# A change to a kernel

A Trainium2 kernel in raw Bass. Each change is traced through the code before it is run; then its result is given, and at the end why.

## The inputs

From the reference program:

~~~python
kernel_name = 'mk_seq_postln_d1_jaxref_r8_635b28'
~~~

The reference program's inputs, by name, type and shape:

~~~text
L0_attn_hidden_states: float32 [4, 256, 512]
L0_attn_in_proj_w: float32 [18560, 512]
L0_attn_conv_w: float32 [10240, 1, 4]
L0_attn_conv_b: float32 [10240]
L0_attn_dt_bias: float32 [128]
L0_attn_A_log: float32 [128]
L0_attn_D: float32 [128]
L0_attn_norm_w: float32 [8192]
L0_attn_out_proj_w: float32 [512, 8192]
L0_ffn_gate_wq: int32 [1376, 512]
L0_ffn_gate_scale: float32 [1376]
L0_ffn_up_wq: int32 [1376, 512]
L0_ffn_up_scale: float32 [1376]
L0_ffn_down_wq: int32 [512, 1376]
L0_ffn_down_scale: float32 [512]
~~~

## The kernel

This version passes the check below. Parts that the changes do not touch are left out, as marked.

~~~python
from contextlib import ExitStack
import numpy as np
import concourse.bass as bass
from concourse import mybir
P = 128
F32, F32R, BF16, I32 = mybir.dt.float32, mybir.dt.float32r, mybir.dt.bfloat16, mybir.dt.int32
ALU = mybir.AluOpType
ACT = mybir.ActivationFunctionType
AX = mybir.AxisListType
BATCH, L, HID = 4, 256, 512
TOK = BATCH * L
NH, HD, NG, NST = 128, 64, 8, 128
DIN = NH * HD
TAPS = 4
EPS = 1e-5
KC = HID // P
TT = TOK // P
NBLK = DIN // P
GB = NBLK // NG
HALF = TOK // 2
SC = L + P
FFN = 1376
FB = -(-FFN // P)
LATE = 8
MASKED = -1.0e30
MG = 4
FIRST = 1
def seq_of(s):
    return 4 * s - 2
def build(nc, hid_t, hid_n, dt_pack, bc_pack, in_pack, out_pack, gu_pack, down_pack, ffn_scale,
          down_scale, s_const, v_const, causal, ident_in, out):
    g_scratch = nc.dram_tensor("g_scratch", [NG, P, BATCH * SC], F32).ap()
    cum_scratch = nc.dram_tensor("cum_scratch", [3, NH, TOK], BF16).ap()
    with ExitStack() as ctx:
        def sb(name, shape, dt=F32):
            return ctx.enter_context(nc.sbuf_tensor(name, shape, dt))
        def sem(name):
            return ctx.enter_context(nc.semaphore(name))
# ... lines 39 to 53 left out
        dt_relu, dt_e, dt_l, dt_t = (work[:, (3 + i) * TOK:(4 + i) * TOK] for i in range(4))
# ... lines 55 to 57 left out
        x_raw = acc[:, :, :].rearrange("p a b -> p (a b)").rearrange("p (k t) -> p k t", k=KC)
        dt_tok = sb("dt_tok", [P, TT, NH])
        g_sb = sb("g_sb", [P, BATCH, SC])
        s_sb = sb("s_sb", [P, 2, 2, 2, L], BF16)
        v_sb = sb("v_sb", [P, 2, 2, 2, L], BF16)
        xc = sb("xc", [P, 2, HALF])
        xs = sb("xs", [P, 2, TT, P])
        m_sb = sb("m_sb", [P, 4, SC])
        cum_parts = m_sb[:, :, :].rearrange("p a b -> p (a b)").bitcast(BF16).rearrange("p (n t) -> p n t", n=3)
        sq = sb("sq", [P, GB, P])
        dsc = sq[:, 0:HID // P, :].rearrange("p a b -> p (a b)")
        scan_ones = sq[:, 0:L // P, :].rearrange("p a b -> p (a b)")
        red = sb("red", [P, P])
        mask = sb("mask", [P, SC])
        ident = sb("ident", [P, P])
        ones = sb("ones", [P, 4])
# ... lines 74 to 76 left out
        ms = sb("ms", [P, TT])
# ... lines 78 to 83 left out
        ip = ctx.enter_context(nc.psum_tensor("ip", [P, 2, 512], F32))
        tr = ctx.enter_context(nc.psum_tensor("tr", [P, 2, 512], F32))
        df = ctx.enter_context(nc.psum_tensor("df", [P, 2, 512], F32))
        yp = ctx.enter_context(nc.psum_tensor("yp", [P, 2, 512], F32))
        SS = 448
        x_in, c_in, acc_in, g_in = [sem(f"x_in{c}") for c in range(KC)], sem("c_in"), sem("acc_in"), sem("g_in")
        raw_in = [sem("raw_in_even"), sem("raw_in_odd")]
        wo_in = [sem("wo_in_even"), sem("wo_in_odd")]
        sv_in = [sem("sv_in0"), sem("sv_in1")]
        g_stored = [sem("g_stored_even"), sem("g_stored_odd")]
        cum_stored, out_stored = sem("cum_stored"), sem("out_stored")
        pool_const, x_hi_done, x_lo_done = sem("pool_const"), sem("x_hi_done"), sem("x_lo_done")
        w_hi_done, w_lo_done, prm_done = sem("w_hi_done"), sem("w_lo_done"), sem("prm_done")
        wo_scaled = sem("wo_scaled")
        wo_hi_done, wo_lo_done = sem("wo_hi_done"), sem("wo_lo_done")
        ip_done, ip_free = sem("ip_done"), sem("ip_free")
        dt_pool = sem("dt_pool")
        dt_act, dt_dve, dt_ready, parts_done = sem("dt_act"), sem("dt_dve"), sem("dt_ready"), sem("parts_done")
        tap0_done, conv_done, tanh_done, silu_done = sem("tap0_done"), sem("conv_done"), sem("tanh_done"), sem("silu_done")
        gtanh_done = sem("gtanh_done")
        g_mm, g_evac, g_masked = sem("g_mm"), sem("g_evac"), sem("g_masked")
        tr_done, tr_free = sem("tr_done"), sem("tr_free")
        diff_done, exp_done, m_done, diag_done = sem("diff_done"), sem("exp_done"), sem("m_done"), sem("diag_done")
        y_free, y_mul = sem("y_free"), sem("y_mul")
        yhi_done, ylo_done, yt_used = sem("yhi_done"), sem("ylo_done"), sem("yt_used")
        sq_done, red_done, ss_done, ms_done, inv_done = (sem(n) for n in ("sq_done", "red_done", "ss_done", "ms_done", "inv_done"))
# ... lines 110 to 118 left out
        def late_down(n):
            return x_hi[:, n - LATE, 0:HID], x_lo[:, n - LATE, 0:HID]
        block = ctx.enter_context(nc.Block())
        def r(ap):
            return ap.bitcast(F32R)
        def bc_bank(j):
            return (ip if j < 2 else yp)[:, j % 2, :]
        def bc_act(par):
            return x_act if par else g_act
        def chunk_tile(c):
            return c // 2, 4 * (c % 2)
        @block.sync
        def _(sp):
# ... lines 132 to 134 left out
            sp.dma_start(w_raw[:, 1, :], bc_pack[0]).then_inc(raw_in[1], 16)
            sp.dma_start(dtp[:, :], dt_pack[:, HID:HID + 2]).then_inc(c_in, 16)
            sp.dma_start(mask[:, :], causal).then_inc(c_in, 16)
            sp.dma_start(ident[:, :], ident_in).then_inc(c_in, 16)
            sp.dma_start(fsc[:, :, :], ffn_scale).then_inc(c_in, 16)
            for q in range(2):
                sp.dma_start(s_sb[:, q, :, :, :], s_const).then_inc(c_in, 16)
                sp.dma_start(v_sb[:, q, :, :, :], v_const).then_inc(c_in, 16)
            def raw_free(s):
                sp.wait_ge(w_lo_done, s - 1)
                sp.wait_ge(prm_done, s - 1)
            def load_bc(s, par):
                raw_free(s)
                sp.dma_start(w_raw[:, par, :], bc_pack[s - 1]).then_inc(raw_in[par], 16)
            def load_in(k, par):
                raw_free(k + 9)
                sp.dma_start(w_raw[:, par, 0:1029], in_pack[k]).then_inc(raw_in[par], 16)
            def store_g(g, par):
                sp.wait_ge(g_masked, g * 4 + 4)
                sp.dma_start(g_scratch[g], g_stage[:, par, :, :]).then_inc(g_stored[par], 16)
# ... lines 155 to 167 left out
            sp.wait_ge(g_stored[0], 16 * 3)
            sp.dma_start(g_sb[:, :, :], g_scratch[0]).then_inc(g_in, 16)
            def load_out(k, par):
                sp.wait_ge(y_free, k * 2)
                sp.wait_ge(wo_lo_done, k * 2)
                sp.dma_start(wo_raw[:, par, :], out_pack[k]).then_inc(wo_in[par], 16)
            def load_sv(k, q):
                rows = cum_scratch[:, :, :].rearrange("n (k h) (q t) -> k q n h t", h=2, q=2)[k, q]
                sp.dma_start(v_sb[0:3, q, :, :, :], rows).then_inc(sv_in[q], 16)
                sp.dma_start(s_sb[3:6, q, :, :, :], rows).then_inc(sv_in[q], 16)
            sp.dma_start(wo_raw[:, 0, :], out_pack[0]).then_inc(wo_in[0], 16)
            sp.wait_ge(parts_done, 3)
            sp.dma_start(cum_scratch.rearrange("n h t -> h n t"), cum_parts[:, :, :]).then_inc(cum_stored, 16)
            sp.wait_ge(cum_stored, 16)
            sp.wait_ge(c_in, 16 * 8)
            load_sv(0, 0)
            load_sv(0, 1)
            store_g(6, 0)
            store_g(7, 1)
            for par in range(2):
                sp.wait_ge(g_stored[par], 16 * NG // 2)
            def one(k, par, ahead=2):
                if ahead >= 2:
                    load_in(k + 2, 1 - par)
                if ahead >= 1:
                    load_out(k + 1, 1 - par)
                    for q in range(2):
                        sp.wait_ge(diff_done, k * 8 + 4 * (q + 1))
                        load_sv(k + 1, q)
            with sp.Fori(0, NG - 1) as g:
                with sp.Fori(0, GB // 2) as pair:
                    for par in range(2):
                        one(g * GB + pair * 2 + par, par)
                sp.wait_ge(m_done, (g + 1) * (8 * GB))
                sp.dma_start(g_sb[:, :, :], g_scratch[g + 1]).then_inc(g_in, 16)
            with sp.Fori(0, GB // 2 - 1) as pair:
                for par in range(2):
# ... lines 205 to 235 left out
            def store_out(t):
                sp.wait_ge(normed, t + (TT + 1))
                sp.dma_start(out[:, t, :], acc[:, t, :]).then_inc(out_stored, 16)
# ... lines 239 to 255 left out
            def inverse_std(n):
                t = n % TT
                pool.wait_ge(ln_var, n + 1)
                pool.tensor_tensor(std_inv[:, t:t + 1], var[:, t:t + 1], neg_half[:, t:t + 1],
                                   ALU.pow).then_inc(ln_inv, 1)
# ... lines 261 to 310 left out
            def one(k, par, kk, g, ahead=True):
                pool.wait_ge(wo_hi_done, k + 1)
                pool.tensor_tensor(r(wo_lo[:, bass.ds(kk, 1), :]), wo_raw[:, par, 0:HID].unsqueeze(1),
                                   wo_hi[:, bass.ds(kk, 1), :], ALU.subtract).then_inc(wo_lo_done, 2)
                if ahead:
                    split_lo(k + 11, 1 - par, 1024, 5)
                gated(k, 0, par, kk, g)
                gated(k, 1, par, kk, g)
# ... lines 319 to 332 left out
                inverse_std(n)
        @block.scalar
        def _(act):
            act.sem_inc(exp_done, 2)
            act.sem_inc(g_evac, 2)
            act.sem_inc(fg_evac, FIRST)
            act.wait_ge(raw_in[0], 16)
# ... lines 340 to 343 left out
            def split_hi(s, par):
                act.wait_ge(raw_in[par], (s - par) * 8 + 16)
                act.wait_ge(ip_done, (s - 2) * 4 + 2)
                act.copy(r(w_hi[:, par, :]), w_raw[:, par, 0:1024]).then_inc(w_hi_done, 1)
            act.wait_ge(raw_in[1], 16)
            act.copy(r(w_hi[:, 1, :]), w_raw[:, 1, 0:1024]).then_inc(w_hi_done, 1)
            act.wait_ge(c_in, 16 * 8)
            act.activation(rate[:, :], dtp[:, 1:2], ACT.Exp).then_inc(dt_act, 1)
            for q in range(2):
                act.wait_ge(ip_done, q + 1)
                act.activation(dt_e[:, q * HALF:(q + 1) * HALF], ip[:, q, :], ACT.Abs,
                               bias=dtp[:, 0:1]).then_inc(dt_act, 1)
            act.wait_ge(dt_act, 3)
            act.activation(dt_e[:, :], dt_e[:, :], ACT.Exp, scale=-1.0).then_inc(dt_act, 1)
            def tap0(seq, c, bank, buf, col, par):
# ... lines 359 to 362 left out
            def tanh(seq, buf, dst):
                act.wait_ge(ip_free, seq + 1)
                act.activation(dst, xc[:, buf, :], ACT.Tanh).then_inc(tanh_done, 1)
# ... lines 366 to 370 left out
            def conv_bc(s, par, stage=0):
                for j in range(1, 5):
                    if stage and 2 <= j < 4:
                        stage_g(s - 2, par, j - 2, first=(stage == 1))
                    if j < 4:
                        tap0(s * 4 + (j - 2), s * 4 + (j - 4), bc_bank(j), j % 2, 5 * (j // 2), par)
                    else:
                        act.wait_ge(prm_done, s + 2)
                        tap0(s * 4 + 2, s * 4, bc_bank(0), 0, 0, 1 - par)
                    i = j - 1
                    tanh(s * 4 + (i - 2), i % 2, bc_act(par)[:, i // 2, (i % 2) * HALF:(i % 2 + 1) * HALF])
                split_hi(s + 2, par)
                if stage:
                    stage_g(s - 2, par, 2)
                    stage_g(s - 2, par, 3)
# ... lines 386 to 397 left out
            def gate_tanh(k, q, par):
                act.wait_ge(ip_done, k * 4 + (37 + q))
                act.activation(g_act[:, par, q * HALF:(q + 1) * HALF], ip[:, q, :], ACT.Tanh,
                               scale=0.5).then_inc(gtanh_done, 1)
            def x_tap0(k, q, par):
                tap0(k * 4 + (34 + q), k * 2 + (32 + q), ip[:, q, :], q, 0, 1 - par)
            def x_tanh(k, q, par):
                tanh(k * 4 + (34 + q), q, x_act[:, par, q * HALF:(q + 1) * HALF])
# ... lines 406 to 412 left out
            gate_tanh(0, 0, 0)
            gate_tanh(0, 1, 0)
            def decay(k, b, heads=(0, 1)):
                act.wait_ge(diag_done, k * 4 + (b + 1))
                for h in heads:
                    u = 2 * b + h
                    act.wait_ge(diff_done, k * 8 + (u + 1))
                    act.activation(m_sb[:, u % 4, :], df[:, u % 2, 0:SC], ACT.Exp).then_inc(exp_done, 1)
            def y_hi(g, c):
                t, b0 = chunk_tile(c)
                act.wait_ge(y_mul, g * (2 * GB) + (2 * GB + (t >= TT // 2)))
                act.wait_ge(yt_used if c % 2 == 0 else out_done, g * TT + (t + 1))
                act.copy(r(yt_hi[:, c % 2, :, :]), y_sb[:, b0:b0 + 4, t * P:(t + 1) * P]).then_inc(yhi_done, 1)
            def one(k, par, kk, g, ahead=2, last=False):
                nxt = 1 - par
                decay(k, 0)
                act.wait_ge(wo_in[par], (k - par) * 8 + 16)
                act.activation(wo_raw[:, par, 0:HID], wo_raw[:, par, 0:HID], ACT.Copy,
                               scale=wo_raw[:, par, HID:HID + 1]).then_inc(wo_scaled, 1)
                if ahead:
                    act.wait_ge(prm_done, k + 11)
                    x_tap0(k + 1, 0, nxt)
                decay(k, 1)
                act.wait_ge(wo_scaled, k + 1)
                act.wait_ge(out_done, g * TT + 1)
                act.copy(r(wo_hi[:, bass.ds(kk, 1), :]), wo_raw[:, par, 0:HID].unsqueeze(1)).then_inc(wo_hi_done, 1)
                if ahead:
                    act.wait_ge(y_mul, k * 2 + 1)
                    x_tap0(k + 1, 1, nxt)
                    x_tanh(k + 1, 0, nxt)
                decay(k, 2)
                if ahead == 2:
                    split_hi(k + 11, nxt)
                if ahead:
                    gate_tanh(k + 1, 0, nxt)
                decay(k, 3, heads=(0,))
                if ahead:
                    x_tanh(k + 1, 1, nxt)
                decay(k, 3, heads=(1,))
                if last:
                    y_hi(g, 0)
                    y_hi(g, 1)
                if ahead:
                    gate_tanh(k + 1, 1, nxt)
            def burst(g, final=False):
                def square(t):
                    act.wait_ge(red_done, g * TT + (t + 1))
                    act.activation(sq[:, :, :], y_sb[:, :, t * P:(t + 1) * P], ACT.Square).then_inc(sq_done, 1)
                square(0)
                if final:
                    gu_hi(0, 0)
                    gu_hi(1, 1)
                for t in range(TT):
                    if t + 1 < TT:
                        y_hi(g, 2 * t + 2)
                        square(t + 1)
                        y_hi(g, 2 * t + 3)
                    if final and t >= 2:
                        turned_hi(t - 2)
            def gu_hi(n, par):
# ... lines 473 to 475 left out
                else:
                    act.wait_ge(fu_done, n * 2 - 2)
                act.copy(r(w_hi[:, par, :]), w_raw[:, par, 0:1024].bitcast(I32)).then_inc(f_hi, 1)
            def turned_hi(t):
                act.wait_ge(xt_done, t + 1)
                act.copy(r(x_hi[:, :, t * P:(t + 1) * P]),
                         tr[:, t % 2, :].rearrange("p (k t) -> p k t", k=KC)).then_inc(xt_hi, 1)
            with act.Fori(0, NG - 1) as g:
                with act.Fori(0, GB // 2 - 1) as pair:
                    for par in range(2):
                        one(g * GB + pair * 2 + par, par, pair * 2 + par, g)
# ... lines 487 to 543 left out
        @block.vector
        def _(dve):
            dve.sem_inc(silu_done, 2)
            dve.sem_inc(y_free, 2)
            dve.sem_inc(out_free, 2)
            dve.sem_inc(ylo_done, FIRST)
            dve.sem_inc(ms_done, FIRST)
            dve.sem_inc(red_done, FIRST)
            dve.sem_inc(fh_done, FIRST)
            for c in range(KC):
                dve.wait_ge(x_hi_done, c + 1)
                dve.tensor_tensor(r(x_lo[:, c, :]), x_raw[:, c, :], x_hi[:, c, :], ALU.subtract).then_inc(x_lo_done, 1)
            dve.wait_ge(c_in, 16 * 8)
            for q in range(2):
                dve.wait_ge(ip_done, q + 1)
                dve.wait_ge(dt_act, q + 2)
                dve.tensor_scalar(dt_relu[:, q * HALF:(q + 1) * HALF], ip[:, q, :], dtp[:, 0:1], 0.0,
                                  ALU.add, ALU.max).then_inc(ip_free, 1)
            def tap(c, s, bank, buf, col, par):
                o = xc[:, buf, :].rearrange("p (b t) -> p b t", b=2)
                i = bank.rearrange("p (b t) -> p b t", b=2)
                if s == 1:
                    dve.wait_ge(tap0_done, c + 1)
                else:
                    dve.wait_ge(conv_done, c * 2 + (s - 1))
                dve.scalar_tensor_tensor(o[:, :, s:], i[:, :, :L - s], prm[:, par, col + 3 - s:col + 4 - s],
                                         o[:, :, s:], ALU.mult,
                                         ALU.add).then_inc(conv_done if s < TAPS - 1 else ip_free, 1)
# ... lines 572 to 574 left out
            def last_silu(s, par):
                silu(s * 4 - 1, 1, bc_act(par)[:, 1, HALF:TOK])
            def conv_bc(s, par, first=False, reciprocals=False):
                for j in range(4):
                    if reciprocals:
                        if j == 0:
                            dve.wait_ge(dt_dve, 3)
                        o = dt_t[:, j * L:(j + 1) * L]
                        dve.reciprocal(o, o).then_inc(dt_dve, 1)
                    tap(s * 4 + (j - 4), 1, bc_bank(j), j % 2, 5 * (j // 2), par)
                    if j >= 1:
                        i = j - 1
                        silu(s * 4 + (i - 4), i % 2, bc_act(par)[:, i // 2, (i % 2) * HALF:(i % 2 + 1) * HALF])
                    elif not first:
                        last_silu(s - 1, 1 - par)
                    for back in (2, 3):
                        tap(s * 4 + (j - 4), back, bc_bank(j), j % 2, 5 * (j // 2), par)
# ... lines 592 to 604 left out
            dve.wait_ge(dt_pool, 3)
            dve.wait_ge(pool_const, 2)
            for b in range(BATCH):
                dve.tensor_tensor_scan(dt_e[:, b * L:(b + 1) * L], scan_ones, dt_t[:, b * L:(b + 1) * L], 0.0,
                                       ALU.mult, ALU.add).then_inc(dt_dve, 1)
            dve.wait_ge(dt_dve, 11)
            dve.tensor_copy(cum_parts[:, 0, :], dt_e[:, :]).then_inc(parts_done, 1)
            dve.wait_ge(parts_done, 1)
            dve.tensor_tensor(dt_e[:, :], dt_e[:, :], cum_parts[:, 0, :], ALU.subtract).then_inc(dt_dve, 1)
            dve.wait_ge(dt_dve, 12)
            dve.tensor_copy(cum_parts[:, 1, :], dt_e[:, :]).then_inc(parts_done, 1)
            dve.wait_ge(parts_done, 2)
            dve.tensor_tensor(cum_parts[:, 2, :], dt_e[:, :], cum_parts[:, 1, :], ALU.subtract).then_inc(parts_done, 1)
            conv_bc(8, 0)
            def x_tap(k, q, s, par):
                tap(k * 2 + (32 + q), s, ip[:, q, :], q, 0, 1 - par)
            def x_silu(k, q, par):
                silu(k * 2 + (32 + q), q, x_act[:, par, q * HALF:(q + 1) * HALF])
            def gate(k, q, par):
                dve.wait_ge(gtanh_done, k * 2 + (q + 1))
                o = g_act[:, par, q * HALF:(q + 1) * HALF]
                dve.scalar_tensor_tensor(o, o, 1.0, ip[:, q, :], ALU.add, ALU.mult).then_inc(ip_free, 1)
            def x_times_dt(k, q, par):
                dve.wait_ge(tr_done, k * 2 + (3 + q))
                o = xs[:, par, 4 * q:4 * q + 4, :].rearrange("p t (h d) -> p t h d", h=2)
                i = tr[:, q, :].rearrange("p (t h d) -> p t h d", t=4, h=2)
                d = dt_tok[:, 4 * q:4 * q + 4, bass.ds(k * 2, 2)].unsqueeze(3).broadcast_to([P, 4, 2, HD])
                dve.tensor_tensor(o, i, d, ALU.mult).then_inc(tr_free, 1)
            for q in range(2):
                dve.wait_ge(tr_done, q + 1)
                dve.tensor_copy(dt_tok[:, 4 * q:4 * q + 4, :],
                                tr[:, q, :].rearrange("p (t h) -> p t h", t=4)).then_inc(tr_free, 1)
# ... lines 637 to 644 left out
            x_silu(0, 1, 0)
            gate(0, 0, 0)
            gate(0, 1, 0)
            dve.wait_ge(tr_free, 2)
            x_times_dt(0, 0, 0)
            x_times_dt(0, 1, 0)
            def score(k, b, h):
                u = 2 * b + h
                dve.wait_ge(exp_done, k * 8 + (u + 3))
                dve.scalar_tensor_tensor(m_sb[:, u % 4, :], m_sb[:, u % 4, :], 1.0, g_sb[:, b, :],
                                         ALU.min, ALU.mult).then_inc(m_done, 1)
            def y_skip(k, q, par):
                x = x_act[:, par, q * HALF:(q + 1) * HALF]
                dve.wait_ge(diag_done, k * 4 + (2 * q + 4))
                dve.scalar_tensor_tensor(x, x, wo_raw[:, par, HID + 1:HID + 2], yp[:, q, :],
                                         ALU.mult, ALU.add).then_inc(y_free, 1)
            def one(k, par, g, ahead=True, last=False):
                nxt = 1 - par
                dve.wait_ge(g_in, g * 16 + 16)
                score(k, 0, 0)
                score(k, 0, 1)
                for b in (1, 2):
                    if ahead:
                        x_tap(k + 1, b - 1, 1, nxt)
                        if b == 2:
                            x_silu(k + 1, 0, nxt)
                    score(k, b, 0)
                    if ahead:
                        x_tap(k + 1, b - 1, 2, nxt)
                    score(k, b, 1)
                    if ahead:
                        x_tap(k + 1, b - 1, 3, nxt)
                if ahead:
                    x_times_dt(k + 1, 0, nxt)
                score(k, 3, 0)
                dve.wait_ge(wo_in[par], (k - par) * 8 + 16)
                if last:
                    y_skip(k, 0, par)
                if ahead:
                    x_silu(k + 1, 1, nxt)
                score(k, 3, 1)
                if ahead:
                    gate(k + 1, 0, nxt)
                if not last:
                    y_skip(k, 0, par)
                    gate(k + 1, 1, nxt)
                    x_times_dt(k + 1, 1, nxt)
                    y_skip(k, 1, par)
            def burst(g, final=False):
                def rest(c):
                    t, b0 = chunk_tile(c)
                    dve.wait_ge(yhi_done, g * (2 * TT) + (c + 1))
                    dve.tensor_tensor(r(yt_lo[:, c % 2, :, :]), y_sb[:, b0:b0 + 4, t * P:(t + 1) * P],
                                      yt_hi[:, c % 2, :, :], ALU.subtract).then_inc(ylo_done, 1)
                def sum_squares(t):
                    dve.wait_ge(sq_done, g * TT + (t + 1))
                    dve.wait_ge(ss_done, g * TT + (t + 1))
                    dve.tensor_reduce(red[:, :], sq[:, :, :].rearrange("p k t -> p t k"), AX.X,
                                      ALU.add).then_inc(red_done, 1)
                rest(0)
                rest(1)
                if not final:
                    gate(g * GB + GB, 1, 0)
                sum_squares(0)
                if not final:
                    x_times_dt(g * GB + GB, 1, 0)
                y_skip(g * GB + (GB - 1), 1, 1)
                if final:
                    gu_lo(0, 0)
                    gu_lo(1, 1)
                for t in range(TT):
                    dve.wait_ge(ss_done, g * TT + (t + 2))
                    dve.tensor_scalar(ms[:, t:t + 1], df[:, 0, SS + t:SS + t + 1], 1.0 / (GB * P), 4 * EPS,
                                      ALU.mult, ALU.add).then_inc(ms_done, 1)
                    if t + 1 < TT:
                        rest(2 * t + 2)
                        sum_squares(t + 1)
                    dve.wait_ge(out_done, g * TT + (t + 2))
                    dve.wait_ge(inv_done, g * TT + (t + 1))
                    dve.scalar_tensor_tensor(acc[:, t, :], ip[:, t % 2, :], inv[:, t:t + 1], acc[:, t, :],
                                             ALU.mult, ALU.add).then_inc(out_free, 1)
                    if t + 1 < TT:
                        rest(2 * t + 3)
                    if final:
                        dve.wait_ge(out_free, (NG - 1) * TT + (t + 3))
                        moments(t)
                        if t >= 2:
                            turned_lo(t - 2)
                        normalize(t)
# ... lines 734 to 750 left out
            def gu_lo(n, par):
                dve.wait_ge(f_hi, n + 1)
                dve.tensor_tensor(r(w_lo[:, par, :]), w_raw[:, par, 0:1024].bitcast(I32), w_hi[:, par, :],
                                  ALU.subtract).then_inc(f_lo, 1)
# ... lines 755 to 831 left out
        def _(pe):
# ... lines 833 to 881 left out
            def step(g, par, of):
                of(g + 2, par, 0)
                of(g + 2, par, 1)
                group_scores(g, par, 0)
                of(g + 2, par, 2)
                group_scores(g, par, 1)
                of(g + 2, par, 3)
                group_scores(g, par, 2)
                group_scores(g, par, 3)
            with pe.Fori(0, NG // 2 - 1) as pair:
                for par in range(2):
                    step(pair * 2 + par, par, bc_unit)
            step(NG - 2, 0, bc_unit)
            pe.wait_ge(c_in, 16 * 8)
            pe.wait_ge(dt_ready, 1)
            for q in range(2):
                for t in range(4):
                    last = pe.transpose(tr[:, q, t * P:(t + 1) * P], dt_l[:, (4 * q + t) * P:(4 * q + t + 1) * P], ident[:, :])
                last.then_inc(tr_done, 1)
            step(NG - 1, 1, unit)
            def turn(k, q, par):
                pe.wait_ge(silu_done, k * 2 + (35 + q))
                pe.wait_ge(tr_free, k * 2 + (1 + q))
                for t in range(4):
                    last = pe.transpose(tr[:, q, t * P:(t + 1) * P], x_act[:, par, (4 * q + t) * P:(4 * q + t + 1) * P],
                                        ident[:, :])
                last.then_inc(tr_done, 1)
            turn(0, 0, 0)
            turn(0, 1, 0)
            pe.wait_ge(g_evac, 2 + NG * BATCH)
            def differences(k, b):
                if b % 2 == 0:
                    pe.wait_ge(sv_in[b // 2], k * 32 + 32)
                for h in range(2):
                    u = 2 * b + h
                    pe.wait_ge(exp_done, k * 8 + (u + 1))
                    s, v = s_sb[:, b // 2, h, b % 2, :], v_sb[:, b // 2, h, b % 2, :]
                    pe.matmul(df[:, u % 2, 0:L], s[:, 0:P], v, start=True, stop=True)
                    pe.matmul(df[:, u % 2, L:SC], s[:, P:L], v[:, P:L], start=True, stop=True).then_inc(diff_done, 1)
            def scan(k, b, par):
                q, o = b // 2, (b % 2) * L
                if b % 2 == 0:
                    pe.wait_ge(tr_free, k * 2 + (3 + q))
                    pe.wait_ge(y_free, k * 2 + (q + 1))
                pe.wait_ge(m_done, k * 8 + (2 * b + 2))
                for j in range(2):
                    for h in range(2):
                        cols = slice(0, L) if j == 0 else slice(L, SC)
                        last = pe.matmul(yp[h * HD:(h + 1) * HD, q, o + j * P:o + L],
                                         xs[:, par, 2 * b + j, h * HD:(h + 1) * HD],
                                         m_sb[:, (2 * b + h) % 4, cols], start=(j == 0), stop=(j == 1),
                                         skip_group_check=True)
                last.then_inc(diag_done, 1)
            def one(k, par, g, ahead=True):
                pe.wait_ge(ms_done, g * TT + 1)
                for b in range(BATCH):
                    differences(k, b)
                    if b < 2:
                        pe.wait_ge(out_free, g * TT + (b + 1))
                    if b > 0:
                        scan(k, b - 1, par)
                    if ahead:
                        unit(k + 10, par, b)
                        if b >= 2:
                            turn(k + 1, b - 2, 1 - par)
                scan(k, BATCH - 1, par)
# ... lines 948 to 954 left out
            def burst(g, read, final=False):
                pe.wait_ge(wo_lo_done, g * (2 * GB) + (2 * GB + 2))
                for c in range(2 * TT):
                    t, b0 = chunk_tile(c)
                    if c == 0:
                        pe.wait_ge(ip_free, read if final else read - 1)
                        pe.wait_ge(yhi_done, g * (2 * TT) + 1)
                    elif c == 2 and not final:
                        pe.wait_ge(ip_free, read)
                    if c > 0:
                        pe.wait_ge(ylo_done, g * (2 * TT) + (c + 2))
                    if c % 2 == 0 and t >= 2:
                        pe.wait_ge(out_free, g * TT + (t + 1))
                    if c % 2 == 1:
                        pe.wait_ge(red_done, g * TT + (t + 2))
                        pe.wait_ge(ms_done, g * TT + (t + 1))
                        pe.matmul(df[:, 0, SS + t:SS + t + 1], red[:, :], ones[:, 0:1], start=True,
                                  stop=True).then_inc(ss_done, 1)
                    parts = [(i, n) for n in range(3) for i in range(4)] if c == 0 else [(i, n) for i in range(4) for n in range(3)]
                    for i, n in parts:
                        if c == 0 and (i, n) == (0, 2):
                            pe.wait_ge(ylo_done, g * (2 * TT) + 2)
                        y, w = ((yt_hi, wo_hi), (yt_hi, wo_lo), (yt_lo, wo_hi))[n]
                        last = pe.matmul(ip[:, t % 2, :], r(y[:, c % 2, i, :]), r(w[:, b0 + i, :]),
                                         start=(c % 2 == 0 and (i, n) == (0, 0)), stop=(c % 2 == 1 and (i, n) == (3, 2)))
                    last.then_inc(yt_used if c % 2 == 0 else out_done, 1)
                    if final and c % 2 == 1 and t >= 1:
                        turn_normed(t - 1)
# ... lines 983 to 1018 left out
            def down(t, half):
                pe.wait_ge(fo_free, t + 1)
                for c in range(3):
                    nb = min(4, FB - 4 * c)
                    par = (3 * half + c) % 2
                    pe.wait_ge(h_lo, t * 3 + (c + 1))
                    pe.wait_ge(fd_lo, LATE if c < 2 else FB)
                    for i in range(nb):
                        blk = 4 * c + i
                        for n in range(3):
                            y = yt_hi if n < 2 else yt_lo
                            w = (wo_lo if n == 1 else wo_hi)[:, blk, :] if blk < LATE else late_down(blk)[n % 2]
                            last = pe.matmul(ip[:, half, :], r(y[:, par, i, :]), r(w), start=(blk == 0 and n == 0),
                                             stop=(blk == FB - 1 and n == 2))
                    if c < 2:
                        last.then_inc(h_used, 1)
                last.then_inc(fo_done, 1)
            with pe.Fori(0, TT // 2) as pair:
                for half in range(2):
                    down(pair * 2 + half, half)
def _difference_rows():
    s = np.zeros((P, L), np.float32)
    v = np.zeros((P, L), np.float32)
    s[0:3] = 1.0
    v[3:6] = -1.0
    for half in range(2):
        for n in range(P // MG):
            row = 32 * (1 + half) + n
            s[row, half * P + n * MG:half * P + (n + 1) * MG] = 1.0
            v[row, half * P:half * P + n * MG] = MASKED
    return s, v
def kernel(**inputs):
    import numpy as _np
    import concourse.bacc as _bacc
# ... lines 1053 to 1067 left out
    def padded(x):
        return _np.concatenate([x, _np.zeros((FB * P - FFN,) + x.shape[1:], x.dtype)], 0)
    def turned(x):
        return padded(x).reshape(FB, P, KC, P).transpose(0, 3, 2, 1).reshape(FB, P, HID)
    gu_pack = _np.concatenate([turned(a["L0_ffn_gate_wq"]), turned(a["L0_ffn_up_wq"])], 2)
    down_pack = padded(a["L0_ffn_down_wq"].T).reshape(FB, P, HID)
    scales = _np.stack([padded(a["L0_ffn_gate_scale"]).reshape(FB, P), padded(a["L0_ffn_up_scale"]).reshape(FB, P)])
    s_rows, v_rows = _difference_rows()
    bf16 = _np.dtype("bfloat16")
    tri = _np.triu(_np.ones((P, P), _np.float32))
    arrays = {
        "hid_t": hid.T.reshape(KC, P, TOK).transpose(1, 0, 2),
        "hid_n": hid.reshape(TT, P, HID).transpose(1, 0, 2),
        "dt_pack": dt_pack, "bc_pack": bc_pack, "in_pack": in_pack, "out_pack": out_pack,
        "gu_pack": gu_pack, "down_pack": down_pack,
        "ffn_scale": scales.transpose(2, 0, 1),
        "down_scale": a["L0_ffn_down_scale"][None, :],
        "s_const": _np.tile(s_rows, (1, 4)).astype(bf16).reshape(P, 2, 2, L),
        "v_const": _np.tile(v_rows, (1, 4)).astype(bf16).reshape(P, 2, 2, L),
        "causal": _np.concatenate([tri, _np.ones((P, P), _np.float32), tri], 1),
        "ident_in": _np.eye(P, dtype=_np.float32),
    }
    nc = _bacc.Bacc("TRN2", target_bir_lowering=False, num_devices=1)
    args = []
    for name in arrays:
        arrays[name] = _np.ascontiguousarray(arrays[name])
        args.append(nc.dram_tensor(name, arrays[name].shape, _mybir.dt.from_np(arrays[name].dtype),
                                   kind="ExternalInput").ap())
    args.append(nc.dram_tensor("out", (P, TT, HID), _mybir.dt.float32, kind="ExternalOutput").ap())
# ... lines 1097 to 1101 left out
~~~

## The check

Each version is built for the chip and then run in the instruction-level simulator with its race detector on. The run must end, and the outputs must be finite and agree with the reference within bounds. A version can fail by a data race, a semaphore race, a deadlock, NaN or inf, wrong values, a read of memory that it has not written, or a refusal by the build. The simulator fills memory that was never written with NaN and refuses most reads of bytes that still belong to an earlier tile.

## Change 1, to the kernel above

~~~diff
--- before.py
+++ after.py
@@ -22,15 +22,13 @@
 FFN = 1376
 FB = -(-FFN // P)
 LATE = 8
-MASKED = -1.0e30
-MG = 4
 FIRST = 1
 def seq_of(s):
     return 4 * s - 2
 def build(nc, hid_t, hid_n, dt_pack, bc_pack, in_pack, out_pack, gu_pack, down_pack, ffn_scale,
-          down_scale, s_const, v_const, causal, ident_in, out):
+          down_scale, causal, ident_in, out):
     g_scratch = nc.dram_tensor("g_scratch", [NG, P, BATCH * SC], F32).ap()
-    cum_scratch = nc.dram_tensor("cum_scratch", [3, NH, TOK], BF16).ap()
+    cum_scratch = nc.dram_tensor("cum_scratch", [NH, TOK], F32).ap()
     with ExitStack() as ctx:
         def sb(name, shape, dt=F32):
             return ctx.enter_context(nc.sbuf_tensor(name, shape, dt))
@@ -58,13 +56,12 @@
         x_raw = acc[:, :, :].rearrange("p a b -> p (a b)").rearrange("p (k t) -> p k t", k=KC)
         dt_tok = sb("dt_tok", [P, TT, NH])
         g_sb = sb("g_sb", [P, BATCH, SC])
-        s_sb = sb("s_sb", [P, 2, 2, 2, L], BF16)
-        v_sb = sb("v_sb", [P, 2, 2, 2, L], BF16)
+        cum_i = sb("cum_i", [P, 2, 2, HALF])
+        neg_cum_j = sb("neg_cum_j", [P, TT, NH])
         xc = sb("xc", [P, 2, HALF])
         xs = sb("xs", [P, 2, TT, P])
         m_sb = sb("m_sb", [P, 4, SC])
-        cum_parts = m_sb[:, :, :].rearrange("p a b -> p (a b)").bitcast(BF16).rearrange("p (n t) -> p n t", n=3)
-        sq = sb("sq", [P, GB, P])
+        sq = xs[:, 1, :, :]
         dsc = sq[:, 0:HID // P, :].rearrange("p a b -> p (a b)")
         scan_ones = sq[:, 0:L // P, :].rearrange("p a b -> p (a b)")
         red = sb("red", [P, P])
@@ -89,7 +86,7 @@
         x_in, c_in, acc_in, g_in = [sem(f"x_in{c}") for c in range(KC)], sem("c_in"), sem("acc_in"), sem("g_in")
         raw_in = [sem("raw_in_even"), sem("raw_in_odd")]
         wo_in = [sem("wo_in_even"), sem("wo_in_odd")]
-        sv_in = [sem("sv_in0"), sem("sv_in1")]
+        cum_in = [sem("cum_in0"), sem("cum_in1")]
         g_stored = [sem("g_stored_even"), sem("g_stored_odd")]
         cum_stored, out_stored = sem("cum_stored"), sem("out_stored")
         pool_const, x_hi_done, x_lo_done = sem("pool_const"), sem("x_hi_done"), sem("x_lo_done")
@@ -98,12 +95,12 @@
         wo_hi_done, wo_lo_done = sem("wo_hi_done"), sem("wo_lo_done")
         ip_done, ip_free = sem("ip_done"), sem("ip_free")
         dt_pool = sem("dt_pool")
-        dt_act, dt_dve, dt_ready, parts_done = sem("dt_act"), sem("dt_dve"), sem("dt_ready"), sem("parts_done")
+        dt_act, dt_dve, dt_ready = sem("dt_act"), sem("dt_dve"), sem("dt_ready")
         tap0_done, conv_done, tanh_done, silu_done = sem("tap0_done"), sem("conv_done"), sem("tanh_done"), sem("silu_done")
         gtanh_done = sem("gtanh_done")
         g_mm, g_evac, g_masked = sem("g_mm"), sem("g_evac"), sem("g_masked")
         tr_done, tr_free = sem("tr_done"), sem("tr_free")
-        diff_done, exp_done, m_done, diag_done = sem("diff_done"), sem("exp_done"), sem("m_done"), sem("diag_done")
+        exp_done, m_done, diag_done = sem("exp_done"), sem("m_done"), sem("diag_done")
         y_free, y_mul = sem("y_free"), sem("y_mul")
         yhi_done, ylo_done, yt_used = sem("yhi_done"), sem("ylo_done"), sem("yt_used")
         sq_done, red_done, ss_done, ms_done, inv_done = (sem(n) for n in ("sq_done", "red_done", "ss_done", "ms_done", "inv_done"))
@@ -137,9 +134,6 @@
             sp.dma_start(mask[:, :], causal).then_inc(c_in, 16)
             sp.dma_start(ident[:, :], ident_in).then_inc(c_in, 16)
             sp.dma_start(fsc[:, :, :], ffn_scale).then_inc(c_in, 16)
-            for q in range(2):
-                sp.dma_start(s_sb[:, q, :, :, :], s_const).then_inc(c_in, 16)
-                sp.dma_start(v_sb[:, q, :, :, :], v_const).then_inc(c_in, 16)
             def raw_free(s):
                 sp.wait_ge(w_lo_done, s - 1)
                 sp.wait_ge(prm_done, s - 1)
@@ -171,17 +165,15 @@
                 sp.wait_ge(y_free, k * 2)
                 sp.wait_ge(wo_lo_done, k * 2)
                 sp.dma_start(wo_raw[:, par, :], out_pack[k]).then_inc(wo_in[par], 16)
-            def load_sv(k, q):
-                rows = cum_scratch[:, :, :].rearrange("n (k h) (q t) -> k q n h t", h=2, q=2)[k, q]
-                sp.dma_start(v_sb[0:3, q, :, :, :], rows).then_inc(sv_in[q], 16)
-                sp.dma_start(s_sb[3:6, q, :, :, :], rows).then_inc(sv_in[q], 16)
+            def load_cum(k, q):
+                rows = cum_scratch.rearrange("(k h) (q t) -> k q h t", h=2, q=2)[k, q]
+                sp.dma_start(cum_i[:, q, :, :], rows.unsqueeze(0).broadcast_to([P, 2, HALF])).then_inc(cum_in[q], 16)
             sp.dma_start(wo_raw[:, 0, :], out_pack[0]).then_inc(wo_in[0], 16)
-            sp.wait_ge(parts_done, 3)
-            sp.dma_start(cum_scratch.rearrange("n h t -> h n t"), cum_parts[:, :, :]).then_inc(cum_stored, 16)
+            sp.wait_ge(dt_dve, 11)
+            sp.dma_start(cum_scratch, dt_e[:, :]).then_inc(cum_stored, 16)
             sp.wait_ge(cum_stored, 16)
-            sp.wait_ge(c_in, 16 * 8)
-            load_sv(0, 0)
-            load_sv(0, 1)
+            load_cum(0, 0)
+            load_cum(0, 1)
             store_g(6, 0)
             store_g(7, 1)
             for par in range(2):
@@ -192,13 +184,13 @@
                 if ahead >= 1:
                     load_out(k + 1, 1 - par)
                     for q in range(2):
-                        sp.wait_ge(diff_done, k * 8 + 4 * (q + 1))
-                        load_sv(k + 1, q)
+                        sp.wait_ge(exp_done, k * 8 + 4 * (q + 1))
+                        load_cum(k + 1, q)
             with sp.Fori(0, NG - 1) as g:
                 with sp.Fori(0, GB // 2) as pair:
                     for par in range(2):
                         one(g * GB + pair * 2 + par, par)
-                sp.wait_ge(m_done, (g + 1) * (8 * GB))
+                sp.wait_ge(m_done, (g + 1) * (8 * GB) + 2)
                 sp.dma_start(g_sb[:, :, :], g_scratch[g + 1]).then_inc(g_in, 16)
             with sp.Fori(0, GB // 2 - 1) as pair:
                 for par in range(2):
@@ -333,7 +325,6 @@
                 inverse_std(n)
         @block.scalar
         def _(act):
-            act.sem_inc(exp_done, 2)
             act.sem_inc(g_evac, 2)
             act.sem_inc(fg_evac, FIRST)
             act.wait_ge(raw_in[0], 16)
@@ -347,7 +338,7 @@
                 act.copy(r(w_hi[:, par, :]), w_raw[:, par, 0:1024]).then_inc(w_hi_done, 1)
             act.wait_ge(raw_in[1], 16)
             act.copy(r(w_hi[:, 1, :]), w_raw[:, 1, 0:1024]).then_inc(w_hi_done, 1)
-            act.wait_ge(c_in, 16 * 8)
+            act.wait_ge(c_in, 16 * 4)
             act.activation(rate[:, :], dtp[:, 1:2], ACT.Exp).then_inc(dt_act, 1)
             for q in range(2):
                 act.wait_ge(ip_done, q + 1)
@@ -413,11 +404,14 @@
             gate_tanh(0, 0, 0)
             gate_tanh(0, 1, 0)
             def decay(k, b, heads=(0, 1)):
-                act.wait_ge(diag_done, k * 4 + (b + 1))
+                act.wait_ge(cum_in[b // 2], k * 16 + 16)
                 for h in heads:
-                    u = 2 * b + h
-                    act.wait_ge(diff_done, k * 8 + (u + 1))
-                    act.activation(m_sb[:, u % 4, :], df[:, u % 2, 0:SC], ACT.Exp).then_inc(exp_done, 1)
+                    u, o, head = 2 * b + h, (b % 2) * L, bass.ds(k * 2 + h, 1)
+                    act.wait_ge(m_done, k * 8 + (u + 1))
+                    act.activation(df[:, u % 2, 0:L], cum_i[:, b // 2, h, o:o + L], ACT.Exp,
+                                   bias=neg_cum_j[:, 2 * b, head])
+                    act.activation(df[:, u % 2, L:SC], cum_i[:, b // 2, h, o + P:o + L], ACT.Exp,
+                                   bias=neg_cum_j[:, 2 * b + 1, head]).then_inc(exp_done, 1)
             def y_hi(g, c):
                 t, b0 = chunk_tile(c)
                 act.wait_ge(y_mul, g * (2 * GB) + (2 * GB + (t >= TT // 2)))
@@ -457,6 +451,8 @@
             def burst(g, final=False):
                 def square(t):
                     act.wait_ge(red_done, g * TT + (t + 1))
+                    if t == 0:
+                        act.wait_ge(diag_done, g * (4 * GB) + (4 * GB + 2))
                     act.activation(sq[:, :, :], y_sb[:, :, t * P:(t + 1) * P], ACT.Square).then_inc(sq_done, 1)
                 square(0)
                 if final:
@@ -480,6 +476,8 @@
                 act.wait_ge(xt_done, t + 1)
                 act.copy(r(x_hi[:, :, t * P:(t + 1) * P]),
                          tr[:, t % 2, :].rearrange("p (k t) -> p k t", k=KC)).then_inc(xt_hi, 1)
+            act.wait_ge(g_evac, 2 + NG * BATCH)
+            act.wait_ge(tr_free, 4)
             with act.Fori(0, NG - 1) as g:
                 with act.Fori(0, GB // 2 - 1) as pair:
                     for par in range(2):
@@ -544,6 +542,7 @@
         @block.vector
         def _(dve):
             dve.sem_inc(silu_done, 2)
+            dve.sem_inc(m_done, 2)
             dve.sem_inc(y_free, 2)
             dve.sem_inc(out_free, 2)
             dve.sem_inc(ylo_done, FIRST)
@@ -553,7 +552,7 @@
             for c in range(KC):
                 dve.wait_ge(x_hi_done, c + 1)
                 dve.tensor_tensor(r(x_lo[:, c, :]), x_raw[:, c, :], x_hi[:, c, :], ALU.subtract).then_inc(x_lo_done, 1)
-            dve.wait_ge(c_in, 16 * 8)
+            dve.wait_ge(c_in, 16 * 4)
             for q in range(2):
                 dve.wait_ge(ip_done, q + 1)
                 dve.wait_ge(dt_act, q + 2)
@@ -607,14 +606,6 @@
             for b in range(BATCH):
                 dve.tensor_tensor_scan(dt_e[:, b * L:(b + 1) * L], scan_ones, dt_t[:, b * L:(b + 1) * L], 0.0,
                                        ALU.mult, ALU.add).then_inc(dt_dve, 1)
-            dve.wait_ge(dt_dve, 11)
-            dve.tensor_copy(cum_parts[:, 0, :], dt_e[:, :]).then_inc(parts_done, 1)
-            dve.wait_ge(parts_done, 1)
-            dve.tensor_tensor(dt_e[:, :], dt_e[:, :], cum_parts[:, 0, :], ALU.subtract).then_inc(dt_dve, 1)
-            dve.wait_ge(dt_dve, 12)
-            dve.tensor_copy(cum_parts[:, 1, :], dt_e[:, :]).then_inc(parts_done, 1)
-            dve.wait_ge(parts_done, 2)
-            dve.tensor_tensor(cum_parts[:, 2, :], dt_e[:, :], cum_parts[:, 1, :], ALU.subtract).then_inc(parts_done, 1)
             conv_bc(8, 0)
             def x_tap(k, q, s, par):
                 tap(k * 2 + (32 + q), s, ip[:, q, :], q, 0, 1 - par)
@@ -625,7 +616,7 @@
                 o = g_act[:, par, q * HALF:(q + 1) * HALF]
                 dve.scalar_tensor_tensor(o, o, 1.0, ip[:, q, :], ALU.add, ALU.mult).then_inc(ip_free, 1)
             def x_times_dt(k, q, par):
-                dve.wait_ge(tr_done, k * 2 + (3 + q))
+                dve.wait_ge(tr_done, k * 2 + (5 + q))
                 o = xs[:, par, 4 * q:4 * q + 4, :].rearrange("p t (h d) -> p t h d", h=2)
                 i = tr[:, q, :].rearrange("p (t h d) -> p t h d", t=4, h=2)
                 d = dt_tok[:, 4 * q:4 * q + 4, bass.ds(k * 2, 2)].unsqueeze(3).broadcast_to([P, 4, 2, HD])
@@ -645,13 +636,19 @@
             x_silu(0, 1, 0)
             gate(0, 0, 0)
             gate(0, 1, 0)
-            dve.wait_ge(tr_free, 2)
+            for q in range(2):
+                dve.wait_ge(tr_done, q + 3)
+                dve.tensor_scalar(neg_cum_j[:, 4 * q:4 * q + 4, :], tr[:, q, :].rearrange("p (t h) -> p t h", t=4),
+                                  -1.0, None, ALU.mult).then_inc(tr_free, 1)
+            dve.wait_ge(tr_free, 4)
             x_times_dt(0, 0, 0)
             x_times_dt(0, 1, 0)
             def score(k, b, h):
                 u = 2 * b + h
-                dve.wait_ge(exp_done, k * 8 + (u + 3))
-                dve.scalar_tensor_tensor(m_sb[:, u % 4, :], m_sb[:, u % 4, :], 1.0, g_sb[:, b, :],
+                if h == 0:
+                    dve.wait_ge(diag_done, k * 4 + (b + 1))
+                dve.wait_ge(exp_done, k * 8 + (u + 1))
+                dve.scalar_tensor_tensor(m_sb[:, u % 4, :], df[:, u % 2, 0:SC], 1.0, g_sb[:, b, :],
                                          ALU.min, ALU.mult).then_inc(m_done, 1)
             def y_skip(k, q, par):
                 x = x_act[:, par, q * HALF:(q + 1) * HALF]
@@ -714,7 +711,7 @@
                     gu_lo(1, 1)
                 for t in range(TT):
                     dve.wait_ge(ss_done, g * TT + (t + 2))
-                    dve.tensor_scalar(ms[:, t:t + 1], df[:, 0, SS + t:SS + t + 1], 1.0 / (GB * P), 4 * EPS,
+                    dve.tensor_scalar(ms[:, t:t + 1], yp[:, 0, SS + t:SS + t + 1], 1.0 / (GB * P), 4 * EPS,
                                       ALU.mult, ALU.add).then_inc(ms_done, 1)
                     if t + 1 < TT:
                         rest(2 * t + 2)
@@ -892,7 +889,7 @@
                 for par in range(2):
                     step(pair * 2 + par, par, bc_unit)
             step(NG - 2, 0, bc_unit)
-            pe.wait_ge(c_in, 16 * 8)
+            pe.wait_ge(c_in, 16 * 4)
             pe.wait_ge(dt_ready, 1)
             for q in range(2):
                 for t in range(4):
@@ -901,29 +898,25 @@
             step(NG - 1, 1, unit)
             def turn(k, q, par):
                 pe.wait_ge(silu_done, k * 2 + (35 + q))
-                pe.wait_ge(tr_free, k * 2 + (1 + q))
+                pe.wait_ge(tr_free, k * 2 + (3 + q))
                 for t in range(4):
                     last = pe.transpose(tr[:, q, t * P:(t + 1) * P], x_act[:, par, (4 * q + t) * P:(4 * q + t + 1) * P],
                                         ident[:, :])
                 last.then_inc(tr_done, 1)
+            pe.wait_ge(dt_dve, 11)
+            for q in range(2):
+                pe.wait_ge(tr_free, q + 1)
+                for t in range(4):
+                    last = pe.transpose(tr[:, q, t * P:(t + 1) * P], dt_e[:, (4 * q + t) * P:(4 * q + t + 1) * P], ident[:, :])
+                last.then_inc(tr_done, 1)
             turn(0, 0, 0)
             turn(0, 1, 0)
-            pe.wait_ge(g_evac, 2 + NG * BATCH)
-            def differences(k, b):
-                if b % 2 == 0:
-                    pe.wait_ge(sv_in[b // 2], k * 32 + 32)
-                for h in range(2):
-                    u = 2 * b + h
-                    pe.wait_ge(exp_done, k * 8 + (u + 1))
-                    s, v = s_sb[:, b // 2, h, b % 2, :], v_sb[:, b // 2, h, b % 2, :]
-                    pe.matmul(df[:, u % 2, 0:L], s[:, 0:P], v, start=True, stop=True)
-                    pe.matmul(df[:, u % 2, L:SC], s[:, P:L], v[:, P:L], start=True, stop=True).then_inc(diff_done, 1)
             def scan(k, b, par):
                 q, o = b // 2, (b % 2) * L
                 if b % 2 == 0:
-                    pe.wait_ge(tr_free, k * 2 + (3 + q))
+                    pe.wait_ge(tr_free, k * 2 + (5 + q))
                     pe.wait_ge(y_free, k * 2 + (q + 1))
-                pe.wait_ge(m_done, k * 8 + (2 * b + 2))
+                pe.wait_ge(m_done, k * 8 + (2 * b + 4))
                 for j in range(2):
                     for h in range(2):
                         cols = slice(0, L) if j == 0 else slice(L, SC)
@@ -935,7 +928,6 @@
             def one(k, par, g, ahead=True):
                 pe.wait_ge(ms_done, g * TT + 1)
                 for b in range(BATCH):
-                    differences(k, b)
                     if b < 2:
                         pe.wait_ge(out_free, g * TT + (b + 1))
                     if b > 0:
@@ -968,7 +960,7 @@
                     if c % 2 == 1:
                         pe.wait_ge(red_done, g * TT + (t + 2))
                         pe.wait_ge(ms_done, g * TT + (t + 1))
-                        pe.matmul(df[:, 0, SS + t:SS + t + 1], red[:, :], ones[:, 0:1], start=True,
+                        pe.matmul(yp[:, 0, SS + t:SS + t + 1], red[:, :], ones[:, 0:1], start=True,
                                   stop=True).then_inc(ss_done, 1)
                     parts = [(i, n) for n in range(3) for i in range(4)] if c == 0 else [(i, n) for i in range(4) for n in range(3)]
                     for i, n in parts:
@@ -1036,17 +1028,6 @@
             with pe.Fori(0, TT // 2) as pair:
                 for half in range(2):
                     down(pair * 2 + half, half)
-def _difference_rows():
-    s = np.zeros((P, L), np.float32)
-    v = np.zeros((P, L), np.float32)
-    s[0:3] = 1.0
-    v[3:6] = -1.0
-    for half in range(2):
-        for n in range(P // MG):
-            row = 32 * (1 + half) + n
-            s[row, half * P + n * MG:half * P + (n + 1) * MG] = 1.0
-            v[row, half * P:half * P + n * MG] = MASKED
-    return s, v
 def kernel(**inputs):
     import numpy as _np
     import concourse.bacc as _bacc
@@ -1072,8 +1053,6 @@
     gu_pack = _np.concatenate([turned(a["L0_ffn_gate_wq"]), turned(a["L0_ffn_up_wq"])], 2)
     down_pack = padded(a["L0_ffn_down_wq"].T).reshape(FB, P, HID)
     scales = _np.stack([padded(a["L0_ffn_gate_scale"]).reshape(FB, P), padded(a["L0_ffn_up_scale"]).reshape(FB, P)])
-    s_rows, v_rows = _difference_rows()
-    bf16 = _np.dtype("bfloat16")
     tri = _np.triu(_np.ones((P, P), _np.float32))
     arrays = {
         "hid_t": hid.T.reshape(KC, P, TOK).transpose(1, 0, 2),
@@ -1082,8 +1061,6 @@
         "gu_pack": gu_pack, "down_pack": down_pack,
         "ffn_scale": scales.transpose(2, 0, 1),
         "down_scale": a["L0_ffn_down_scale"][None, :],
-        "s_const": _np.tile(s_rows, (1, 4)).astype(bf16).reshape(P, 2, 2, L),
-        "v_const": _np.tile(v_rows, (1, 4)).astype(bf16).reshape(P, 2, 2, L),
         "causal": _np.concatenate([tri, _np.ones((P, P), _np.float32), tri], 1),
         "ident_in": _np.eye(P, dtype=_np.float32),
     }
~~~

### Trace

1. The hunks in order.
- Constants: `MASKED` and `MG` go, `s_const` and `v_const` leave the arguments, and `cum_scratch` becomes F32 `[NH, TOK]`.
- SBUF: `s_sb`, `v_sb`, `cum_parts` and the separate `sq` go. `cum_i` and `neg_cum_j` are added, and `sq` becomes `xs[:, 1]`.
- Semaphores: `sv_in` becomes `cum_in`; `parts_done` and `diff_done` go.
- SP: four `c_in` loads go, `load_cum` broadcasts rows, and the wait on `m_done` gains 2.
- ACT: the `exp_done` seed goes, `decay` writes `df`, `square(0)` waits `diag_done`, and two waits precede the loop.
- DVE: `m_done` is seeded with 2, `neg_cum_j` is written from `tr`, `score` reads `df`, and `ms` reads `yp`.
- PE: `differences` goes, two groups of four transposes of `dt_e` are added, `tr_free` and `m_done` counts shift, and the sum of squares goes to `yp[:, 0, 448+t]`.
- Host: the rows and arrays are removed.

2. Space. `s_sb` and `v_sb` free 4096 bytes each and `sq` frees 4096, which is 12288. `cum_i` takes 2048*4 = 8192 and `neg_cum_j` takes 8*128*4 = 4096, also 12288. The sum is unchanged.

3. `c_in`. Printed loads are `dtp`, `mask`, `ident` and `fsc`: 64 = 16*4. The old 8 was these plus four. The printed waits on ACT, DVE and PE all change to 64. The body of `mask_g` is unseen, so nothing is claimed of it.

4. Is `dt_e` complete and intact? `dt_dve` reaches 11 after four scans, the number the old DVE wait used. SP stores at 11, waits `cum_stored` 16, then loads. PE transposes at 11. The residual subtract that used to overwrite `dt_e` is gone, so full values are stored. A later owner of `work` is in unseen lines; gated output for k depends on the scan results, which depend on both the loads and the transposes.

5. `tr` counts. `tr_done`: dt tiles 1,2; cum tiles 3,4; `turn(k,q)` gives 2k+5+q, which `x_times_dt` awaits. `tr_free`: 1,2 from `dt_tok`, 3,4 from `neg_cum_j`, then 2k+5+q. `turn(0,0)` waits 3 and `turn(1,0)` waits 5, the free of `x_times_dt(0,0)`. `scan(0)` waits 5 and 6. At k=63, `scan` waits 131 and 132. All match.

6. Can the prologue lock? The PE cum transposes need `tr_free` 1,2, given by the `dt_tok` copies before DVE waits `tr_done` 3. ACT waits `tr_free` 4 after its prologue tanh work, and DVE reaches the negations after gates whose tanh ACT has already issued. `g_evac` was formerly required by PE before ACT could obtain any difference, so placing the full wait on ACT adds no new dependency in the printed lines. No cycle.

7. `df` ring. `m_done` starts at 2. `decay` u waits 8k+u+1, which is score u-2 finished. For k=0, u=0 passes on the seed; u=2 waits 3, score 0; at k=63, u=7 it waits 512, score 5 of that k. `score` waits `exp_done` 8k+u+1 with the seed removed. The first activation carries no increment, but ScalarE's queue is strict FIFO by the Trainium skill's tensor page, and the second activation's completion covers both. ACT writes one bank while DVE reads the other.

8. `m_sb` ring. Slot u%4 was last read by `scan(k, b-2)`. Is that read ordered? The old `decay` count k*4+b+1 and `y_skip`'s k*4+4 for q=0 show `diag_done` was seeded with 2 in unseen PE lines. Then the wait in `score` at h == 0 means exactly scan b-2, and covers h=1. `scan` waits 8k+2b+4 = 2 plus 2b+2 scores. Does it lock? `score(k,2)` needs scan(k,0), issued on PE at b=1 ahead of `unit(k+10, par, 1)`; scan(k,1) precedes `unit` 2 and `turn(k+1, 0, 1 - par)`. `x_times_dt(k+1,0)` needs that turn and stands after `x_tap(k+1,0,3)` and `x_silu(k+1,0)`. It advances.

9. Loads. `cum_in[q]` gains one 16 per k, and `decay` waits 16k+16. The refill waits `exp_done` 8k+4(q+1): all reads of that half, two batches by two heads. The source `[2, 512]` is broadcast to 128 partitions, and the slice `o:o+256` with bias tile 2b, then `o+128:o+256` with tile 2b+1, gives cum_i-cum_j as before. `g_sb` is refilled at 64(g+1)+2, the last score of the group.

10. `sq` on `xs[:, 1]`. PE reads it in the scans of odd k. `square(0)` waits 32g+34 = 2+32(g+1), every scan of the group. Later squares wait `red_done`. `x_times_dt(8g+8, 1, 0)` writes buffer 0. The next write of buffer 1 is for 8g+9, after DVE's wait for `ss_done` 8g+9, raised by the matmul that waits `red_done` 8g+9, the last `tensor_reduce`. `scan_ones` is read by scans that PE awaits with `dt_dve` 11 before the `dt_e` transposes, and DVE waits their `tr_done` 3 and 4 before k=1's write. `dsc` keeps its place in `sq`; its load and any late alias of `xs` are in lines left out.

11. Sum of squares in `yp` bank 0. Columns 448 to 455 belong to batch 1's output. Is that output consumed? With `last`, `y_skip(k, 0, par)` precedes `sum_squares(0)` on DVE, and the matmul waits `red_done` 8g+2, that reduce. `y_skip(...,1)` reads bank 1. Each next matmul waits `ms_done` 8g+t+1, so PE never writes while DVE reads the previous column. The next group waits `ms_done` 8(g+1)+1 before scanning. `start=True` clears the bank's bits, harmless since every scan piece restarts with j=0. By the printed order the final `ms` read precedes `normalize(7)`; the bank waits of the FFN's gate and up matmuls are unseen.

12. Operand legality. ACT reads SBUF and writes fp32 PSUM. `score` has one PSUM tensor and one SBUF tensor. The bias is `[P, 1]` at a register offset; whether the builder accepts that form is not shown to be forbidden. `tensor_scalar` reads PSUM into SBUF in fp32.

13. Values above the diagonal. The old rows put -1e30 there in groups of four; now cum_i-cum_j for i<j is positive, up to 127 steps long, and Exp may overflow to inf in `df`. `ALU.min` with 1.0 turns inf into 1, and the causal mask in `g_sb` makes the product 0, so no NaN reaches `m_sb`. An overflow could still count as inf on the way if intermediates are checked; the stated requirement is finite outputs. The magnitude of dt times rate is not printed.

14. Weighing. No certain fault was found. The riskiest new access is the reuse of `xs[:, 1]` for squares, closed by `act.wait_ge(diag_done, g * (4 * GB) + (4 * GB + 2))`. The main residual risk is inf from the unmasked Exp, clamped by `ALU.min`; next is an unseen line tied to a changed count or alias. The forecast is a pass.

Verdict before the run: it passes the check (chance of passing: 70 in 100).

### Result

The version produced NaN or inf.

~~~text
NonfiniteError: dt.float32@cum_i_set+512:[[2048, 128], [1, 256]]_acted has 513 nonfinite elements, 1.5655517578125%
~~~

## Trying a fix

Step 13 found this fault. The message's offset 512 in `cum_i` is q=0, h=1, columns 0 to 255, and its 513 nonfinite elements are Exp overflows above the diagonal, rejected before `ALU.min`. The exponent must be capped at zero before every Exp.

~~~diff
--- before.py
+++ after.py
@@ -58,5 +58,5 @@
         g_sb = sb("g_sb", [P, BATCH, SC])
         cum_i = sb("cum_i", [P, 2, 2, HALF])
-        neg_cum_j = sb("neg_cum_j", [P, TT, NH])
+        cum_j = sb("cum_j", [P, TT, NH])
         xc = sb("xc", [P, 2, HALF])
         xs = sb("xs", [P, 2, TT, P])
@@ -101,5 +101,5 @@
         g_mm, g_evac, g_masked = sem("g_mm"), sem("g_evac"), sem("g_masked")
         tr_done, tr_free = sem("tr_done"), sem("tr_free")
-        exp_done, m_done, diag_done = sem("exp_done"), sem("m_done"), sem("diag_done")
+        diff_done, exp_done, m_done, diag_done = sem("diff_done"), sem("exp_done"), sem("m_done"), sem("diag_done")
         y_free, y_mul = sem("y_free"), sem("y_mul")
         yhi_done, ylo_done, yt_used = sem("yhi_done"), sem("ylo_done"), sem("yt_used")
@@ -409,8 +409,10 @@
                     u, o, head = 2 * b + h, (b % 2) * L, bass.ds(k * 2 + h, 1)
                     act.wait_ge(m_done, k * 8 + (u + 1))
-                    act.activation(df[:, u % 2, 0:L], cum_i[:, b // 2, h, o:o + L], ACT.Exp,
-                                   bias=neg_cum_j[:, 2 * b, head])
-                    act.activation(df[:, u % 2, L:SC], cum_i[:, b // 2, h, o + P:o + L], ACT.Exp,
-                                   bias=neg_cum_j[:, 2 * b + 1, head]).then_inc(exp_done, 1)
+                    act.activation(df[:, u % 2, 0:L], cum_i[:, b // 2, h, o:o + L], ACT.Relu,
+                                   bias=cum_j[:, 2 * b, head], scale=-1.0).then_inc(diff_done, 1)
+                    act.activation(df[:, u % 2, L:SC], cum_i[:, b // 2, h, o + P:o + L], ACT.Relu,
+                                   bias=cum_j[:, 2 * b + 1, head], scale=-1.0).then_inc(diff_done, 1)
+                    act.wait_ge(diff_done, k * 16 + (2 * u + 2))
+                    act.activation(df[:, u % 2, 0:SC], df[:, u % 2, 0:SC], ACT.Exp, scale=-1.0).then_inc(exp_done, 1)
             def y_hi(g, c):
                 t, b0 = chunk_tile(c)
@@ -639,6 +641,6 @@
             for q in range(2):
                 dve.wait_ge(tr_done, q + 3)
-                dve.tensor_scalar(neg_cum_j[:, 4 * q:4 * q + 4, :], tr[:, q, :].rearrange("p (t h) -> p t h", t=4),
-                                  -1.0, None, ALU.mult).then_inc(tr_free, 1)
+                dve.tensor_copy(cum_j[:, 4 * q:4 * q + 4, :],
+                                tr[:, q, :].rearrange("p (t h) -> p t h", t=4)).then_inc(tr_free, 1)
             dve.wait_ge(tr_free, 4)
             x_times_dt(0, 0, 0)
~~~

Relu yields max(cum_j-cum_i, 0), and Exp with scale -1 then stays at or below 1, equal to the old clamped value. The two Relus and the wait make 16 `diff_done` counts per k, so the in-place read is ordered. `exp_done` counts and space are unchanged. The residual risk is a second fault in an unseen alias of `xs` or of the FFN banks. Chance of passing: 77 in 100.

The patched version passed the check.

The run confirms that `ACT.Relu` followed by Exp with scale -1 removes the nonfinite values; the patched version was not run on a chip. It cures the fault for finite differences of any size, since the exponent never exceeds zero. "must be capped at zero" is too strong: the first kernel left up to 3 positive steps. The price is a third activation and a wait per head; `ALU.min` stays, now redundant.

## Why change 1 failed

The deciding rule is the check's: NaN or inf fails a version, and the simulator applies that to the result of an activation, not to `out` alone. So the exponent has to stay below the point, near 88.7, where fp32 Exp overflows, even at elements which later arithmetic discards.

Before change 1, the `MASKED` rows in steps of `MG = 4` did this, leaving at most 3 positive steps.

On a chip (not run), `ALU.min` with 1.0 and the causal zero in `g_sb` would likely discard the value, so this is likely a checker-only objection.

The trace in hindsight. Step 13 reached the place and then closed it wrongly. It called "finite outputs" the stated requirement, though the check also lists "NaN or inf" among the failures without limiting it to outputs, and the step itself allowed that an inf on the way might count.

It also stopped at "The magnitude of dt times rate is not printed". The removed lines carried evidence: `MASKED = -1.0e30` was applied before Exp although `ALU.min` and the causal mask already stood after it. A guard that later arithmetic makes redundant for the result most plausibly protects the intermediate. With 127 steps, an average of only 0.7 per step suffices to pass 88.7. Step 14 named inf from the unmasked Exp as the main residual risk, but took the clamp by `ALU.min` as the answer and forecast a pass.

Step 12 left the register-offset bias open; the build accepted it, and the patched version passed with the same form of bias. The shifted counts of `tr_free`, `m_done` and `cum_in`, and the reuse of `xs[:, 1]` for `sq`, stand unchanged in the patched version, which passed.

To carry over. When a change removes a mask applied before Exp, bound the largest exponent over the masked region too: a later min and multiply by zero does not help where the check rejects an inf on the way.
